# A change to a kernel

A Trainium2 kernel in raw Bass. Each change is traced through the code before it is run; then its result is given, and at the end why.

## The inputs

From the reference program:

~~~python
kernel_name = 'mk_seq_postln_d1_jaxref_r4_79ec0b'
_drawn_inputs = setup_inputs
def setup_inputs(seed: int=0):
    np.random.seed(seed)
    _w = jnp.asarray
    def _L0_attn_setup():
        import jax, jax.numpy as jnp
        import numpy as np
        H = 16
        DK = 128
        DV = 128
        M = 64
        EPS = 1e-05
        CLAMP = 32.0
        ROPE_BASE = 10000.0
        def _rope(x, cos, sin):
            x1, x2 = jnp.split(x, 2, axis=-1)
            return jnp.concatenate([x1 * cos - x2 * sin, x2 * cos + x1 * sin], axis=-1)
        key = jax.random.key(seed)
        ks = jax.random.split(key, 9)
        B, T, D = (1, 512, 512)
        sc = 0.02
        return {'hidden_states': jax.random.normal(ks[0], (B, T, D), jnp.float32), 'Wq': jax.random.normal(ks[1], (H * DK, D), jnp.float32) * sc, 'Wk': jax.random.normal(ks[2], (H * DK, D), jnp.float32) * sc, 'Wv': jax.random.normal(ks[3], (H * DV, D), jnp.float32) * sc, 'Wg': jax.random.normal(ks[4], (H * DV, D), jnp.float32) * sc, 'Wo': jax.random.normal(ks[5], (D, H * DV), jnp.float32) * sc, 'Ws1': jax.random.normal(ks[6], (16, D), jnp.float32) * sc, 'Ws2': jax.random.normal(ks[7], (H * M, 16), jnp.float32) * sc, 'bs2': jnp.zeros((H * M,), jnp.float32), 'g_norm_weight': jnp.ones((DV,), jnp.float32)}
    _L0_attn_in = _L0_attn_setup()
    def _L0_ffn_setup():
        import jax, jax.numpy as jnp
        import numpy as np
        key = jax.random.key(seed)
        k1, k2, k3, k4 = jax.random.split(key, 4)
        B, S, D_IN, D_OUT = (4, 1024, 512, 512)
        x = jax.random.normal(k1, (B, S, D_IN), dtype=jnp.float32)
        weight = jax.random.normal(k2, (D_OUT, D_IN), dtype=jnp.float32) * 0.02
        scale_weight = jax.random.uniform(k3, (D_OUT,), dtype=jnp.float32, minval=0.5, maxval=1.5)
        bias = jax.random.normal(k4, (D_OUT,), dtype=jnp.float32) * 0.02
        return {'x': x, 'weight': weight, 'scale_weight': scale_weight, 'bias': bias}
    _L0_ffn_in = _L0_ffn_setup()
    _d = {'L0_attn_hidden_states': _L0_attn_in['hidden_states'], 'L0_attn_Wq': _L0_attn_in['Wq'], 'L0_attn_Wk': _L0_attn_in['Wk'], 'L0_attn_Wv': _L0_attn_in['Wv'], 'L0_attn_Wg': _L0_attn_in['Wg'], 'L0_attn_Wo': _L0_attn_in['Wo'], 'L0_attn_Ws1': _L0_attn_in['Ws1'], 'L0_attn_Ws2': _L0_attn_in['Ws2'], 'L0_attn_bs2': _L0_attn_in['bs2'], 'L0_attn_g_norm_weight': _L0_attn_in['g_norm_weight'], 'L0_ffn_weight': _L0_ffn_in['weight'], 'L0_ffn_scale_weight': _L0_ffn_in['scale_weight'], 'L0_ffn_bias': _L0_ffn_in['bias']}
    _x0 = _d['L0_attn_hidden_states']
    _d['L0_attn_hidden_states'] = jax.random.normal(jax.random.fold_in(jax.random.key(seed), 1), (4, 512, 512), dtype=_x0.dtype)
    del _x0
    return _d
def setup_inputs(seed=0):
    import zlib
    import numpy as np
    out = dict(_drawn_inputs(seed))
    spreads = {'L0_attn_bs2': (0.0, 0.8), 'L0_attn_g_norm_weight': (1.0, 0.2)}
    factors = {'L0_attn_Wq': 8.0,
     'L0_attn_Wk': 8.0,
     'L0_attn_Ws1': 8.0,
     'L0_attn_Ws2': 8.0,
     'L0_ffn_bias': 3.39}
    for name, (base, spread) in spreads.items():
        noise = np.random.default_rng([zlib.crc32(name.encode()), seed]).standard_normal(out[name].shape)
        drawn = base * np.exp(spread * noise) if base else spread * noise
        out[name] = jnp.asarray(drawn.astype(out[name].dtype))
    for name, factor in factors.items():
        out[name] = (out[name] * factor).astype(out[name].dtype)
    return out
~~~

## The kernel

This version passes the check below. Parts that the changes do not touch are left out, as marked.

~~~python
from contextlib import ExitStack
import concourse.bass as bass
from concourse import mybir
P = 128
BATCH, T, D = 4, 512, 512
HEADS, DK, DV, M = 16, 128, 128, 64
RANK = 16
HG = 4
GROUPS = HEADS // HG
CB = T // P
CHUNKS = BATCH * CB
STEPS = GROUPS * CHUNKS
KT = D // P
F = HG * DK
H = HG * M
CLAMP, EPS = 32.0, 1e-5
SCALE = DK ** -0.5
WQ, WK, WV, WG, WO = range(5)
# ... lines 19 to 30 left out
def gated_slot_attention_block(nc, hs_cols, hs_rows, w_groups, ws1, small_in, ffn_w, ffn_scale, ffn_bias, out):
    with ExitStack() as ctx:
        def sb(name, cols, dt=F32):
# ... lines 34 to 36 left out
        def sem(name):
            return ctx.enter_context(nc.semaphore(name))
        x_dram = nc.dram_tensor("x_scratch", (1 + CHUNKS + STEPS, P, D), F32, kind="Internal").ap()
        w_hi = [sb(f"w_hi{m}", KT * F, F32R) for m in range(4)]
        w_lo = [sb(f"w_lo{m}", KT * F, F32R) for m in range(4)]
        wo_hi, wo_lo = sb("wo_hi", HG * D, F32R), sb("wo_lo", HG * D, F32R)
        w_raw = [sb(f"w_raw{s}", KT * F) for s in range(2)]
# ... lines 44 to 54 left out
        masked, o_sq, kT = [sb(n, F)[:, :] for n in ("masked", "o_sq", "kT")]
        gate = [sb(f"gate{s}", F)[:, :] for s in range(2)]
        kv = [sb(f"kv{s}", 2 * F)[:, :] for s in range(2)]
        prob, okT, s_clip = [sb(n, H)[:, :] for n in ("prob", "okT", "s_clip")]
        es = [sb(f"es{s}", H)[:, :] for s in range(2)]
        hs_raw = [sb(f"hs_raw{s}", KT * P) for s in range(2)]
        hs_hi = [sb(f"hs_hi{s}", KT * 2 * P, F32R) for s in range(2)]
        hs_lo = [sb(f"hs_lo{s}", KT * 2 * P, F32R) for s in range(2)]
        qT = [sb(f"qT{s}", HG * 2 * P) for s in range(2)]
# ... lines 64 to 69 left out
        pT, states, s1 = sb("pT", H), sb("states", 2 * H), sb("s1", H)
        o_gated = sb("o_gated", F)
        oT = sb("oT", 2 * F, F32R)
        oT_hi, oT_lo = oT[:, 0:F], oT[:, F:2 * F]
        ws2_low = oT
        part = [sb(f"part{s}", D) for s in range(2)]
        bank_qv, bank_kg, bank_t, bank_a, bank_c, bank_e = [
# ... lines 77 to 87 left out
        def o_of(h):
            start = 512 * (h % 2) + H + P * (h // 2)
            return bank_wo[:, start:start + P]
        def okT_of(h):
            rows, at = slice(64 * (h % 2), 64 * (h % 2) + 64), H + P * (h // 2)
            return bank_wo[rows, at:at + P]
# ... lines 94 to 101 left out
        x_row, x1, x1T_hi, x1T_lo = [quarters(t) for t in (w_raw[1], w_raw[0], w_hi[2], w_lo[2])]
        x1_bias, y_row, z = [[t[:, :] for t in four] for four in (
            (qT[0][:, 0:D], kv[0][:, 0:D], kv[1][:, 0:D], qT[0][:, D:2 * D]), (kT, kv[0][:, D:2 * D], kv[1][:, D:2 * D], o_sq), (gate[0], gate[1], masked, rope_a))]
        banks_T, banks_ffn = (bank_c, bank_e, bank_a, bank_s), (bank_qv, bank_kg, bank_t, bank_o)
        FIRST, SECOND = 0, 1
        STATS, MEAN_VAR, VAR_EPS, NEG_MEAN, RSTD, SHIFT, ROWS = range(7)
        norms = []
        for name in ("first", "second"):
            four = [sb(f"{name}_norm{s}", 12) for s in range(LAST)]
# ... lines 111 to 117 stand in the diff
        w_in = [sem(f"w_in{s}") for s in range(2)]
        halves_set, ones_set, ws2_made = sem("halves_set"), sem("ones_set"), sem("ws2_made")
        u_mm, u_hi_made, u_made = sem("u_mm"), sem("u_hi_made"), sem("u_made")
        ws1_hi_made, ws1_lo_made = sem("ws1_hi_made"), sem("ws1_lo_made")
        hs_hi_made, hs_lo_made = sem("hs_hi_made"), sem("hs_lo_made")
        w_hi_made, w_lo_made, wk_lo_made, wo_hi_made, wo_lo_made = [
            sem(n) for n in ("w_hi_made", "w_lo_made", "wk_lo_made", "wo_hi_made", "wo_lo_made")]
        q_mm, k_mm, v_mm, g_mm, s_mm, out_mm = [sem(n) for n in ("q_mm", "k_mm", "v_mm", "g_mm", "s_mm", "out_mm")]
        a_mm, okT_mm, w2_mm, o_mm, states_mm, esT_mm = [
            sem(n) for n in ("a_mm", "okT_mm", "w2_mm", "o_mm", "states_mm", "esT_mm")]
        kT_mm, pT_mm, ok_mm, oT_mm, s1_mm = [sem(n) for n in ("kT_mm", "pT_mm", "ok_mm", "oT_mm", "s1_mm")]
        s1_made, k_states_made = sem("s1_made"), sem("k_states_made")
        q_turned, q_summed, k_turned, k_summed = [sem(n) for n in ("q_turned", "q_summed", "k_turned", "k_summed")]
        kT_made, v_made, states_made, a_masked, w2_masked = [
            sem(n) for n in ("kT_made", "v_made", "states_made", "a_masked", "w2_masked")]
        th_made, gate_made, s_clipped, es_made, esT_made, cumsT_made = [
            sem(n) for n in ("th_made", "gate_made", "s_clipped", "es_made", "esT_made", "cumsT_made")]
        ok_scaled, ok_maxed, ok_shifted, prob_made, prob_summed, pT_made = [
            sem(n) for n in ("ok_scaled", "ok_maxed", "ok_shifted", "prob_made", "prob_summed", "pT_made")]
        o_squared, sq_summed, eps_scaled, var_made, rms_made, o_gated_made, o_norm_made = [
            sem(n) for n in ("o_squared", "sq_summed", "eps_scaled", "var_made", "rms_made", "o_gated_made",
                             "o_norm_made")]
        oT_hi_made, oT_lo_made, part_made = sem("oT_hi_made"), sem("oT_lo_made"), sem("part_made")
        bias_in, wf_scaled_made, wf_hi_made, wf_lo_made = [
            sem(n) for n in ("bias_in", "wf_scaled_made", "wf_hi_made", "wf_lo_made")]
        x_in = [sem(f"x_in{s}") for s in range(LAST)]
        z_out = [sem(f"z_out{s}") for s in range(LAST)]
        norm_sems = [[sem(f"{name}_{what}_made") for what in
                      ("stats", "mean_var", "var_eps", "neg_mean", "rstd", "shift", "rows")]
                     for name in ("first", "second")]
        biased_made, x1T_mm, x1T_hi_made, x1T_lo_made, ffn_mm, y_made = [
            sem(n) for n in ("biased_made", "x1T_mm", "x1T_hi_made", "x1T_lo_made", "ffn_mm", "y_made")]
# ... lines 150 to 156 left out
        def all_steps_in_line(body):
            for u in range(GROUPS * BATCH):
                g, b = divmod(u, BATCH)
                last = b == BATCH - 1
                changes = last and g < GROUPS - 1
                for c in range(CB):
                    body(u, g, b, c, changes, CB if changes or not last else CB - 1 - c)
        SLOT = {WQ: 1, WK: 0, WV: 1, WG: 0, WO: 0}
        def wo_in(g, b):
# ... lines 166 to 173 stand in the diff
        def in_pair(pair, j):
            buffer, e = pair_of(j)
            return pair[buffer][:, :].rearrange("p (k e t) -> p k e t", e=2, t=P)[:, :, e, :]
        def tiles_of(ap):
            return ap.rearrange("p (k t) -> p k t", t=P)
        def ws1_of(which):
            return ws1_split[:, :].rearrange("p (k e x) -> p k e x", e=2, x=64)[:, :, which, :]
        def ws1_tiles():
            return ws1_raw[:, :].rearrange("p (k x) -> p k x", x=64)
# ... lines 183 to 189 stand in the diff
            return ap.rearrange("p (h x) -> p h x", h=n)
        def over_heads(ap, n=HG):
            return ap.unsqueeze(1).broadcast_to([P, n, ap.shape[1]])
        def over_columns(ap, n):
            return ap.unsqueeze(2).broadcast_to([P, ap.shape[1], n])
        def last_phase(eng, lag_max, tick, begin=LAST, before=LAST, after={}):
            for t in range(begin, before):
# ... lines 197 to 206 left out
        def kv_of(slot, which):
            return kv[slot].rearrange("p (h e x) -> p h e x", e=2, x=P)[:, :, which, :]
# ... lines 209 to 212 left out
        def _(sp):
            def load_hs(slot, chunk):
                sp.dma_start(hs_raw[slot][:, :], hs_cols[chunk]).then_inc(hs_in[slot], 16)
            def load_x(slot, row):
                sp.dma_start(part[slot][:, :], row).then_inc(part_in[slot], 16)
            def load_w(m, g):
                sp.dma_start(w_raw[SLOT[m]][:, :], w_groups[g, m]).then_inc(w_in[SLOT[m]], 16)
            def w_split(hi, lo):
# ... lines 221 to 249 stand in the diff
                sp.wait_ge(norm_sems[FIRST][ROWS], j + (1 - LAST))
            def step(u, g, b, c, last, left):
                if left == CB - 1:
                    sp.dma_start(w_raw[1][:, :], ffn_w).then_inc(w_in[1], 16)
                    sp.dma_start(scale_row[:, :], ffn_scale.partition_broadcast(P)).then_inc(scale_in, 16)
                if left == 1:
                    sp.wait_ge(wf_hi_made, 1)
                    sp.wait_ge(wf_lo_made, 1)
                    for j in range(LAST):
                        load_row(j, j)
                if not left:
                    sp.wait_ge(k_summed, STEPS)
                    sp.dma_start(bias_row[:, :], ffn_bias.partition_broadcast(P)).then_inc(bias_in, 16)
                i = done(u, c)
                if i + 4 <= STEPS:
                    sp.wait_ge(hs_hi_made, i + 2)
                    sp.wait_ge(hs_lo_made, i + 2)
                    load_hs(c % 2, (i + 3) % CHUNKS)
                if c == 0 and last:
                    load_w(WQ, g + 1)
                if c == 3 and last:
                    sp.wait_ge(wk_lo_made, g + 1)
                    load_w(WG, g + 1)
                if c == 1 and left >= CB:
                    sp.wait_ge(wo_hi_made, u + 1)
                    sp.wait_ge(wo_lo_made, u + 1)
# ... lines 276 to 283 left out
                if stores > 0:
                    sp.wait_ge(stored[(c + 1) % 2], stores * 16)
                row = u * CB + c
                load_x((c + 1) % 2, hs_rows[row] if row < CHUNKS else x_dram[row + 1])
                if row:
                    sp.wait_ge(part_made, row)
                    sp.dma_start(x_dram[row + CHUNKS], part[c % 2][:, :]).then_inc(stored[c % 2], 16)
# ... lines 291 to 297 left out
            sp.wait_ge(part_made, STEPS)
            sp.dma_start(x_dram[STEPS + CHUNKS], part[0][:, :]).then_inc(stored[0], 16)
            for s in range(2):
                sp.wait_ge(stored[s], 16 * LOOP_STORES[s])
            with sp.Fori(2, CHUNKS // LAST) as r:
# ... lines 303 to 305 left out
            for s in range(LAST):
                sp.wait_ge(z_out[s], 16 * CHUNKS // LAST)
        @block.gpsimd
# ... lines 309 to 318 stand in the diff
                pool.tensor_tensor(qT[pair % 2][:, F * half:F * half + F], rope_a[:, :], rope_b[:, :], ALU.add
                                   ).then_inc(q_summed, 1)
# ... lines 321 to 328 stand in the diff
            hs_split(3)
            hs_split(4)
# ... lines 331 to 342 left out
            def o_norm(j):
# ... lines 344 to 347 left out
                pool.tensor_tensor(per_head(o_gated[:, :]), per_head(o_gated[:, :]), over_columns(rms[:, :], DV),
                                   ALU.mult).then_inc(o_norm_made, 1)
            def step(u, g, b, c, last, left):
# ... lines 351 to 357 left out
                if left:
# ... lines 359 to 361 left out
                    if last and c == 2:
                        pool.wait_ge(w_hi_made, g * 4 + 2)
                        pool.tensor_tensor(w_lo[WK][:, :], w_raw[SLOT[WK]][:, :], w_hi[WK][:, :].bitcast(F32),
                                           ALU.subtract).then_inc(wk_lo_made, 1)
# ... lines 366 to 376 left out
        def _(act):
            def copy(dst, src, scale=1.0):
                return act.activation(dst, src, ACT.Copy, scale=scale)
            def u_hi(n, chunks=1):
                act.wait_ge(u_mm, n)
                if n > chunks:
                    act.wait_ge(u_made, n - chunks)
                cols = slice(0, P * chunks)
                act.activation(u_rounded[:, cols], u_acc[:, cols], ACT.Identity, bias=one_row
                               ).then_inc(u_hi_made, chunks)
                copy(u_scaled[:, cols], u_acc[:, cols], u_of_own).then_inc(u_hi_made, chunks)
            def ws2_hi(a, b):
                copy(ws2_low[:, a:b], ws2_raw[:, a:b]).then_inc(ws2_made, 1)
# ... lines 390 to 404 stand in the diff
            def from_bank(dst, src, wait, n, made):
# ... lines 406 to 435 stand in the diff
                act.wait_ge(norm_sems[which][RSTD], j + 1)
                act.activation(shift[:, :], neg_mean[:, :], ACT.Copy, scale=rstd[:, 0:1]
                               ).then_inc(norm_sems[which][SHIFT], 1)
                act.wait_ge(norm_sems[which][SHIFT], j + 1)
                act.activation(dst, src, ACT.Identity, bias=shift[:, 0:1], scale=rstd[:, 0:1]
                               ).then_inc(norm_sems[which][ROWS], 1)
            def turned_x1(j, slot):
                act.wait_ge(x1T_mm, j + 1)
                copy(x1T_hi[slot], banks_T[slot][:, :]).then_inc(x1T_hi_made, 1)
# ... lines 445 to 458 left out
            def step(u, g, b, c, last, left):
                i, n = done(u, c), done(u, c, 1)
                if last and c == 3:
                    w_split(WV, next_raw_in(WV, g))
                if c % 2 and i + 4 <= STEPS:
                    hs_split(i + 3)
                if not left:
                    tick(1, 1)
                if has_low_rank(i):
                    u_hi(i + 3, 2)
                if i > 1:
                    from_bank(oT_hi, bank_t[:, :], oT_mm, i - 1, oT_hi_made)
                if last and c == 1:
                    act.wait_ge(q_mm, i + 2)
                    w_split(WQ, next_raw_in(WQ, g))
                if last and c == 3:
                    w_split(WG, next_raw_in(WG, g))
                if left == CB - 2:
                    act.wait_ge(wf_scaled_made, KT)
                    act.wait_ge(q_mm, STEPS)
                    copy(wf_hi[:, :], w_raw[1][:, :]).then_inc(wf_hi_made, 1)
# ... lines 480 to 483 left out
                if left:
                    exp_s((c + 1) % 2, n)
                    from_bank(kv_of((c + 1) % 2, 1), per_head(bank_qv[:, :]), v_mm, n, v_made)
                if last and c == 2:
                    w_split(WK, next_raw_in(WK, g))
                if c == 0:
# ... lines 490 to 492 left out
                    copy(wo_hi[:, :], w_raw[0][:, :], gn).then_inc(wo_hi_made, 1)
# ... lines 494 to 497 left out
                if left:
                    from_bank(esT[:, :], esT_acc, esT_mm, n, esT_made)
                    act.wait_ge(g_mm, n)
                    act.activation(gate[(c + 1) % 2][:, :], bank_kg[:, :], ACT.Tanh, scale=0.5).then_inc(th_made, 1)
# ... lines 502 to 505 left out
                act.activation(by_parity(o_sq[:, :]), paired(1), ACT.Square).then_inc(o_squared, 1)
                if c < CB - 1:
                    act.wait_ge(states_mm, carried(u, c))
                    copy(state_of(states, 0), state_of(bank_c, 0)).then_inc(k_states_made, 1)
                    copy(state_of(states, 1), state_of(bank_c, 1)).then_inc(states_made, 1)
# ... lines 511 to 515 left out
            last_phase(act, 4, tick, begin=5, before=2 * LAST)
        @block.vector
        def _(dve):
            def minus_hi(dst, src, hi):
                return dve.tensor_tensor(dst, src, hi.bitcast(F32), ALU.subtract)
            def u_lo(n, chunks=1):
                dve.wait_ge(u_hi_made, 2 * n)
                cols = slice(0, P * chunks)
                dve.scalar_tensor_tensor(u_all[:, P * (n - chunks):P * n], u_rounded[:, cols].bitcast(F32), u_of_hi,
                                         u_scaled[:, cols], ALU.mult, ALU.add).then_inc(u_made, chunks)
            def ws2_lo(a, b, n):
# ... lines 527 to 537 stand in the diff
                dve.tensor_tensor(rope_a[:, :].rearrange(halves, x=DK // 2), x,
                                  over_heads(cos_t[:, 64 * chunk:64 * chunk + 64], 2 * HG), ALU.mult)
                sins = sin_t[:, 128 * chunk:128 * chunk + 128]
# ... lines 541 to 545 left out
            def rotate_q(n, bank_in):
                pair, _ = half_of(n)
                at = slice(2 * P * (pair % 2), 2 * P * (pair % 2) + 2 * P)
                dve.wait_ge(q_mm, n)
                two_heads = "p (h t) -> p h t"
                dve.tensor_tensor(rope_a[:, :].rearrange(two_heads, h=2), bank_in[:, :].rearrange(two_heads, h=2),
                                  over_heads(cos_q[:, at], 2), ALU.mult)
                for to, off in ((slice(0, 64), slice(64, P)), (slice(64, P), slice(0, 64))):
                    last = dve.tensor_tensor(rope_b[to, :].rearrange(two_heads, h=2),
                                             bank_in[off, :].rearrange(two_heads, h=2),
                                             sin_q[to, at].unsqueeze(1).broadcast_to([64, 2, 2 * P]), ALU.mult)
                last.then_inc(q_turned, 1)
            def rotate_k(chunk, n):
                dve.wait_ge(k_mm, n)
                if n + 1 <= STEPS:
                    dve.wait_ge(q_summed, n + 1)
                else:
                    dve.wait_ge(k_summed, n - 1)
                rotate(chunk, bank_kg, k_turned, n)
            def w_split(m, n):
                dve.wait_ge(w_hi_made, n)
                minus_hi(w_lo[m][:, :], w_raw[SLOT[m]][:, :], w_hi[m][:, :]).then_inc(w_lo_made, 1)
            def w_split_half(m, n, half):
                dve.wait_ge(w_hi_made, n)
                cols = slice(KT * F // 2 * half, KT * F // 2 * (half + 1))
# ... lines 571 to 573 left out
            def lo(dst, src, hi, hi_made, n, made):
                dve.wait_ge(hi_made, n)
                minus_hi(dst, src, hi).then_inc(made, 1)
# ... lines 577 to 579 left out
            def make_gate(slot, n):
                dve.wait_ge(th_made, n)
                dve.scalar_tensor_tensor(gate[slot][:, :], gate[slot][:, :], 1.0, bank_kg[:, :], ALU.add, ALU.mult
                                         ).then_inc(gate_made, 1)
            def make_enz(slot, n, first):
# ... lines 585 to 587 left out
                for r in range(2):
                    initial = 0.0 if first else cumsT[1 - slot][:, P * r + P - 1:P * r + P]
                    cols = slice(P * r, P * r + P)
                    dve.tensor_tensor_scan(cumsT[slot][:, cols], ones[:, :], esT[:, cols], initial, ALU.mult, ALU.add
# ... lines 592 to 594 left out
            def mask_a(n):
                dve.wait_ge(a_mm, n)
                dve.tensor_tensor(per_head(masked[:, :]), per_head(bank_a[:, :]), over_heads(keep), ALU.mult
# ... lines 598 to 601 left out
                                  keep.unsqueeze(1).unsqueeze(1).broadcast_to([P, 2, 2, P]), ALU.mult
                                  ).then_inc(w2_masked, 1)
            first_lo(WQ)
# ... lines 605 to 625 stand in the diff
                for k in range(KT):
                    cols = slice(D * k, D * k + D)
                    dve.tensor_tensor(w_raw[1][:, cols], w_raw[1][:, cols], scale_row[:, :], ALU.mult
                                      ).then_inc(wf_scaled_made, 1)
            def split_ffn():
                dve.wait_ge(wf_hi_made, 1)
                minus_hi(wf_lo[:, :], w_raw[1][:, :], wf_hi[:, :]).then_inc(wf_lo_made, 1)
# ... lines 633 to 645 left out
            def tick(t, s, split=True):
                first, second, middle = [staged(t, s, lag) for lag in (0, 4, 2)]
                if first[2]:
                    j, slot, _ = first
                    dve.wait_ge(x_in[slot], (j - slot) * (16 // LAST) + 16)
                    stats(FIRST, slot, x_row[slot])
                if second[2]:
                    j, slot, _ = second
# ... lines 654 to 662 left out
                if middle[2] and split:
                    j, slot, _ = middle
# ... lines 665 to 671 left out
            def step(u, g, b, c, last, left):
                i, n = done(u, c), done(u, c, 1)
                if last and c == 3:
                    w_split_half(WV, g * 4 + 3, 0)
                if i + 2 <= STEPS:
                    dve.wait_ge(k_summed, i)
                    rotate_q(i + 2, bank_qv)
                if not left:
                    x1T_split(0, 0)
                dve.wait_ge(okT_mm, i)
                dve.scalar_tensor_tensor(okT, okT_acc, SCALE, enzT[:, :], ALU.mult, ALU.mult).then_inc(ok_scaled, 1)
                if i > 1:
# ... lines 684 to 689 stand in the diff
                dve.tensor_reduce(ok_max[:, :], per_head(ok_acc), AX.X, ALU.max).then_inc(ok_maxed, 1)
                dve.wait_ge(ok_maxed, i)
                dve.tensor_tensor(per_head(prob), per_head(ok_acc), over_columns(ok_max[:, :], M), ALU.subtract
# ... lines 693 to 695 left out
                if left:
                    rotate_k((c + 1) % CB, n)
                    clip(n)
                dve.wait_ge(prob_made, i)
                dve.tensor_reduce(p_sum[:, :], per_head(prob), AX.X, ALU.add).then_inc(prob_summed, 1)
                dve.wait_ge(pT_mm, i)
                dve.tensor_tensor(pT[:, :], bank_t[:, 0:H], enzT[:, :], ALU.mult).then_inc(pT_made, 1)
# ... lines 703 to 708 stand in the diff
                    w_split(WG, g * 4 + 4)
                if left == CB - 1:
# ... lines 711 to 718 left out
                if i > 1:
                    dve.wait_ge(out_mm, i - 1)
                    dve.wait_ge(part_in[c % 2], parts_of(c % 2, u * (CB // 2) + c // 2 + 1) * 16)
                    dve.tensor_tensor(part[c % 2][:, :], bank_a[:, :], part[c % 2][:, :], ALU.add
# ... lines 723 to 732 left out
                dve.tensor_tensor(by_parity(o_gated[:, :]), paired(1), by_parity(gate[c % 2]), ALU.mult
                                  ).then_inc(o_gated_made, 1)
                dve.tensor_reduce(sum_sq[:, :], per_head(o_sq[:, :]), AX.X, ALU.add).then_inc(sq_summed, 1)
                dve.wait_ge(sq_summed, i)
                dve.wait_ge(eps_scaled, i)
                dve.scalar_tensor_tensor(var[:, :], sum_sq[:, :], 4.0 / DV, eps_sum[:, :], ALU.mult, ALU.add
# ... lines 739 to 744 stand in the diff
                                             ALU.mult, ALU.subtract).then_inc(wo_lo_made, 1)
            all_steps_in_line(step)
            def last_oT():
                lo(oT_lo, bank_o[:, :], oT_hi, oT_hi_made, STEPS, oT_lo_made)
            def last_part():
                dve.wait_ge(out_mm, STEPS)
                dve.wait_ge(part_in[0], STEPS // 2 * 16)
                dve.tensor_tensor(part[0][:, :], bank_a[:, :], part[0][:, :], ALU.add).then_inc(part_made, 1)
# ... lines 753 to 756 left out
            last_phase(dve, 4, tick, begin=6, before=2 * LAST)
        @block.tensor
        def _(pe):
            def product(dst, lhs, rhs, start=True, stop=True, **kw):
                for n, (x, y) in enumerate(((lhs[0], rhs[0]), (lhs[0], rhs[1]), (lhs[1], rhs[0]))):
                    mm = pe.matmul(dst, x, y, start=start and n == 0, stop=stop and n == 2, **kw)
                return mm
            def cols(pair, a, n):
                return tuple(t[:, a:a + n] for t in pair)
            def chunk_tile(j, k):
                buffer, e = pair_of(j)
                return cols((hs_hi[buffer], hs_lo[buffer]), 2 * P * k + P * e, P)
            def project_q(n, dst, k):
                pair, half = half_of(n)
                hi, lo = cols((hs_hi[pair % 2], hs_lo[pair % 2]), 2 * P * k, 2 * P)
                for x in range(2):
                    w_cols = slice(F * k + P * (2 * half + x), F * k + P * (2 * half + x) + P)
                    out_cols = dst[:, 2 * P * x:2 * P * x + 2 * P]
                    pe.matmul(out_cols, w_hi[WQ][:, w_cols], hi, start=k == 0 and x == 0, stop=False,
                              skip_group_check=True)
                    pe.matmul(out_cols, w_hi[WQ][:, w_cols], lo, start=False, stop=False, skip_group_check=True)
                    mm = pe.matmul(out_cols, w_lo[WQ][:, w_cols], hi, start=False, stop=k == KT - 1,
                                   skip_group_check=True)
                return mm
# ... lines 781 to 797 left out
            def s2_of(h):
                at = 2 * P * (h // 2) + P
                return states[64 * (h % 2):64 * (h % 2) + 64, at:at + P]
            def qT_of(j, h):
                buffer, e = pair_of(j)
                return qT[buffer][:, 2 * P * h + P * e:2 * P * h + P * e + P]
            def scores(n):
                pe.wait_ge(kT_made, n)
                pe.wait_ge(q_summed, 2 * ((n - 1) // 2) + 2)
                for h in range(HG):
                    mm = pe.matmul(bank_a[:, P * h:P * h + P], kT[:, P * h:P * h + P], qT_of(n, h),
                                   start=True, stop=True)
                mm.then_inc(a_mm, 1)
            def low_rank_pair(n):
                pair, _ = half_of(n)
                for k in range(KT):
                    hi, lo = cols((hs_hi[pair % 2], hs_lo[pair % 2]), 2 * P * k, 2 * P)
                    pe.matmul(u_acc, ws1_split[:, P * k:P * k + P], hi, start=k == 0, stop=False,
                              skip_group_check=True)
# ... lines 817 to 851 stand in the diff
            turn_es(0, 1)
            pe.wait_ge(k_summed, 1)
            transposes(kv[0], apart=2 * P).then_inc(kT_mm, 1)
            pe.wait_ge(q_turned, 2)
            scores(1)
            def ffn(j, slot):
                pe.wait_ge(x1T_lo_made, j + 1)
                for k in range(KT):
                    mm = product(banks_ffn[slot][:, :], cols((x1T_hi[slot], x1T_lo[slot]), P * k, P),
                                 cols((wf_hi, wf_lo), D * k, D), start=k == 0, stop=k == KT - 1)
# ... lines 862 to 874 left out
            def step(u, g, b, c, last, left):
# ... lines 876 to 878 left out
                if i + 2 <= STEPS:
                    pair, _ = half_of(i + 2)
                    pe.wait_ge(hs_hi_made, 2 * pair + 2)
                    pe.wait_ge(hs_lo_made, 2 * pair + 2)
# ... lines 883 to 888 stand in the diff
                if has_low_rank(i):
                    pe.wait_ge(ws1_lo_made, 1)
# ... lines 891 to 900 left out
                for h in range(HG):
                    head = slice(P * h, P * h + P)
                    mm = pe.matmul(okT_of(h), es[now][:, M * h:M * h + M], masked[:, head], start=h < 2,
                                   stop=c == 0, skip_group_check=True)
                if c:
                    for h in range(HG):
                        mm = pe.matmul(okT_of(h), s1[:, M * h:M * h + M], qT_of(i, h), start=False, stop=True,
                                       skip_group_check=True)
                mm.then_inc(okT_mm, 1)
                if i > 1:
                    pe.wait_ge(o_norm_made, i - 1)
                    transposes(o_gated).then_inc(oT_mm, 1)
                if not left:
                    pe.wait_ge(esT_made, i)
                    turn_x1(1, 1)
                if left:
# ... lines 917 to 922 stand in the diff
                    pe.wait_ge(u_hi_made, 2 * (i + 3))
                for r in range(2):
                    mm = pe.transpose(ok_acc[:, P * r:P * r + P], okT[:, P * r:P * r + P], ident)
# ... lines 926 to 929 left out
                if left:
                    if last and c == CB - 1:
                        pe.wait_ge(ws2_made, 6)
                    u_cols = slice(P * (i % CHUNKS), P * (i % CHUNKS) + P)
# ... lines 934 to 936 left out
                        pe.wait_ge(q_turned, i + 2)
                    else:
# ... lines 939 to 944 stand in the diff
                    pe.wait_ge(oT_lo_made, i - 1)
                transposes(prob, HG // 2).then_inc(pT_mm, 1)
# ... lines 947 to 949 left out
                if i > 1:
                    for h in range(HG):
                        mm = product(bank_a[:, :], cols((oT_hi, oT_lo), P * h, P), cols((wo_hi, wo_lo), D * h, D),
# ... lines 953 to 958 left out
                for h in range(HG):
                    rows, at = slice(64 * (h % 2), 64 * (h % 2) + 64), slice(P * (h // 2), P * (h // 2) + P)
                    mm = pe.matmul(w2_of(h), esT[rows, at], pT[rows, at], start=True, stop=True)
                if c:
                    for h in range(HG):
                        rows, at = slice(64 * (h % 2), 64 * (h % 2) + 64), slice(P * (h // 2), P * (h // 2) + P)
                        mm = pe.matmul(o_of(h), pT[rows, at], s2_of(h), start=False, stop=False,
                                       skip_group_check=True)
                mm.then_inc(w2_mm, 1)
                if left:
                    pe.wait_ge(esT_made, i)
                    turn_es(nxt, n)
# ... lines 971 to 976 stand in the diff
                if not left:
                    pe.wait_ge(part_made, i - 1)
                    turn_x1(2, 2)
                pe.wait_ge(w2_masked, i)
                for h in range(HG):
                    head = slice(P * h, P * h + P)
                    mm = pe.matmul(o_of(h), masked[:, head], kv[now][:, 2 * P * h + P:2 * P * h + 2 * P], start=False, stop=True,
                                   skip_group_check=True)
                mm.then_inc(o_mm, 1)
                if c < CB - 1:
                    for h in range(HG):
                        mm = pe.matmul(bank_c[64 * (h % 2):64 * (h % 2) + 64, 2 * P * (h // 2):2 * P * (h // 2) + 2 * P],
                                       es[now][:, M * h:M * h + M], kv[now][:, 2 * P * h:2 * P * h + 2 * P],
                                       start=c == 0 and h < 2, stop=True, skip_group_check=True)
# ... lines 991 to 1021 left out
            last_phase(pe, 2, tick, begin=5, before=2 * LAST, after={5: lambda: pe.wait_ge(part_made, STEPS)})
def kernel(**inputs):
# ... lines 1024 to 1028 left out
    hs = arr("L0_attn_hidden_states").reshape(CHUNKS, P, D)
    hs_cols = hs.reshape(CHUNKS, P, KT, P).transpose(0, 3, 2, 1).reshape(CHUNKS, P, KT * P)
# ... lines 1031 to 1033 left out
    w_groups = np.stack([grouped(arr("L0_attn_" + n)) for n in ("Wq", "Wk", "Wv", "Wg")] + [wo], axis=1)
# ... lines 1035 to 1051 left out
    at = np.arange(P)
# ... lines 1053 to 1085 left out
~~~

## The check

Each version is built for the chip and then run in the instruction-level simulator with its race detector on. The run must end, and the outputs must be finite and agree with the reference within bounds. A version can fail by a data race, a semaphore race, a deadlock, NaN or inf, wrong values, a read of memory that it has not written, or a refusal by the build. The simulator fills memory that was never written with NaN and refuses most reads of bytes that still belong to an earlier tile.

## Change 1, to the kernel above

~~~diff
--- before.py
+++ after.py
@@ -111,7 +111,8 @@
             norms.append([[t[:, a:z] for t in four] for a, z in ((0, 6), (6, 8), (8, 9), (9, 10), (10, 11), (11, 12))])
         const_in, ws1_in, ws2_in, scale_in = sem("const_in"), sem("ws1_in"), sem("ws2_in"), sem("scale_in")
         part_in = [sem(f"part_in{s}") for s in range(2)]
-        first_in = [[sem(f"first_in{s}_{k}") for k in range(KT)] for s in range(2)]
+        first_in = [[sem(f"first_in{m}_{k}") for k in range(KT)] for m in range(4)]
+        first_hs_in = sem("first_hs_in")
         first_hi_made, first_lo_made = sem("first_hi_made"), sem("first_lo_made")
         stored = [sem(f"stored{s}") for s in range(2)]
         hs_in = [sem(f"hs_in{s}") for s in range(2)]
@@ -166,8 +167,12 @@
             return g * 6 + b + 1
         def next_raw_in(m, g):
             return g * 6 + (5 if m == WK else 6) if SLOT[m] == 0 else g * 2 + (1 if m == WQ else 2)
-        def first_quarter(m, k):
-            return slice(F * k, F * k + F), 16 * (1 if m in (WQ, WK) else 2), KT * m + k + 1
+        hs_first = part[0]
+        first_raw = [[w_raw[1][:, F * k:F * k + F] for k in range(KT)], [w_raw[0][:, F * k:F * k + F] for k in range(KT)],
+                     [kv[1][:, 0:F], kv[1][:, F:2 * F], qT[1][:, 0:F], qT[1][:, F:2 * F]],
+                     [o_sq, o_gated[:, :], states[:, :], gate[1]]]
+        def first_cols(k):
+            return slice(F * k, F * k + F)
         FFN_RAW_IN = 2 * GROUPS - 1
         def pair_of(j):
             return (j - 1) // 2 % 2, (j - 1) % 2
@@ -183,7 +188,7 @@
         def has_low_rank(i):
             return i % 2 == 1 and i + 3 <= CHUNKS
         def hs_loaded(j):
-            return 16 * ((j - 1) // 2 + 1)
+            return 16 * ((j - 1) // 2 + (1 if j % 2 == 0 else 0))
         def half_of(n):
             return (n - 1) // 2, (n - 1) % 2
         def per_head(ap, n=HG):
@@ -221,29 +226,29 @@
                 sp.wait_ge(w_hi_made, hi)
                 sp.wait_ge(w_lo_made, lo)
             def load_first(m, k):
-                cols, _, _ = first_quarter(m, k)
-                sp.dma_start(w_raw[SLOT[m]][:, cols], w_groups[0, m][:, cols]).then_inc(first_in[SLOT[m]][k], 16)
-            load_hs(0, 0)
+                sp.dma_start(first_raw[m][k], w_groups[0, m][:, first_cols(k)]).then_inc(first_in[m][k], 16)
+            sp.dma_start(hs_first[:, :], hs_cols[0]).then_inc(first_hs_in, 16)
+            load_first(WQ, 0)
             load_hs(1, 1)
-            for k in (0, 2):
-                load_first(WQ, k)
+            load_first(WQ, 2)
             for k in range(KT):
                 load_first(WK, k)
             sp.dma_start(small[:, 0:TABLE_COLS], small_in[:, 0:TABLE_COLS]).then_inc(const_in, 16)
             sp.dma_start(ws1_raw[:, :], ws1).then_inc(ws1_in, 16)
             for k in range(KT):
-                sp.wait_ge(first_lo_made, KT * WQ + k + 1)
                 load_first(WV, k)
             sp.dma_start(small[:, TABLE_COLS:], small_in[:, TABLE_COLS:]).then_inc(ws2_in, 16)
             for k in range(KT):
-                sp.wait_ge(first_lo_made, KT * WK + k + 1)
                 load_first(WG, k)
-            for slot in range(2):
-                sp.wait_ge(hs_lo_made, slot + 1)
-                sp.wait_ge(u_mm, slot + 1)
-                load_hs(slot, slot + 2)
-            sp.wait_ge(first_lo_made, KT * WG + KT)
+            load_hs(0, 2)
+            sp.wait_ge(q_mm, 2)
+            sp.wait_ge(u_mm, 2)
+            sp.wait_ge(hs_lo_made, 2)
+            load_hs(1, 3)
+            sp.wait_ge(k_mm, 1)
+            sp.wait_ge(first_lo_made, KT * WK + KT)
             load_w(WO, 0)
+            sp.wait_ge(g_mm, 1)
             def load_row(j, s):
                 sp.dma_start(x_row[s], x_dram[j + (1 + STEPS)]).then_inc(x_in[s], 16)
             def row_free(j):
@@ -309,10 +314,10 @@
         def _(pool):
             pool.memset(minus_half[:, :], -0.5).then_inc(halves_set, 1)
             pool.memset(ones[:, :], 1.0).then_inc(ones_set, 1)
-            def hs_split(j):
+            def hs_split(j, counted=1):
                 pool.wait_ge(hs_hi_made, j)
                 pool.tensor_tensor(in_pair(hs_lo, j), tiles_of(hs_raw[(j - 1) % 2][:, :]),
-                                   in_pair(hs_hi, j).bitcast(F32), ALU.subtract).then_inc(hs_lo_made, 1)
+                                   in_pair(hs_hi, j).bitcast(F32), ALU.subtract).then_inc(hs_lo_made, counted)
             def q_sum(n):
                 pair, half = half_of(n)
                 pool.wait_ge(q_turned, n)
@@ -321,8 +326,7 @@
             def k_sum(slot, n):
                 pool.wait_ge(k_turned, n)
                 pool.tensor_tensor(kv_of(slot, 0), per_head(rope_a[:, :]), per_head(rope_b[:, :]), ALU.add).then_inc(k_summed, 1)
-            hs_split(1)
-            hs_split(2)
+            hs_split(2, 2)
             q_sum(1)
             q_sum(2)
             k_sum(0, 1)
@@ -390,15 +394,14 @@
                 copy(ws2_raw[:, a:b], ws2_raw[:, a:b], w_of_own).then_inc(ws2_made, 1)
             def first_hi(m):
                 for k in range(KT):
-                    cols, loaded, _ = first_quarter(m, k)
-                    act.wait_ge(first_in[SLOT[m]][k], loaded)
-                    copy(w_hi[m][:, cols], w_raw[SLOT[m]][:, cols]).then_inc(first_hi_made, 1)
+                    act.wait_ge(first_in[m][k], 16)
+                    copy(w_hi[m][:, first_cols(k)], first_raw[m][k]).then_inc(first_hi_made, 1)
             def w_split(m, loads):
                 act.wait_ge(w_in[SLOT[m]], 16 * loads)
                 copy(w_hi[m][:, :], w_raw[SLOT[m]][:, :]).then_inc(w_hi_made, 1)
-            def hs_split(j):
+            def hs_split(j, counted=1):
                 act.wait_ge(hs_in[(j - 1) % 2], hs_loaded(j))
-                copy(in_pair(hs_hi, j), tiles_of(hs_raw[(j - 1) % 2][:, :])).then_inc(hs_hi_made, 1)
+                copy(in_pair(hs_hi, j), tiles_of(hs_raw[(j - 1) % 2][:, :])).then_inc(hs_hi_made, counted)
             def exp_s(slot, n):
                 act.wait_ge(s_clipped, n)
                 act.activation(es[slot][:, :], s_clip[:, :], ACT.Exp).then_inc(es_made, 1)
@@ -406,30 +409,29 @@
                 act.wait_ge(wait, n)
                 copy(dst, src).then_inc(made, 1)
             for k in (1, 3):
-                cols, _, _ = first_quarter(WQ, k)
-                act.dma_start(w_raw[SLOT[WQ]][:, cols], w_groups[0, WQ][:, cols]).then_inc(first_in[SLOT[WQ]][k], 16)
+                act.dma_start(first_raw[WQ][k], w_groups[0, WQ][:, first_cols(k)]).then_inc(first_in[WQ][k], 16)
             act.wait_ge(halves_set, 1)
             copy(sum_sq[:, :], minus_half[:, :])
-            hs_split(1)
-            hs_split(2)
+            hs_split(2, 2)
             first_hi(WQ)
             first_hi(WK)
             act.wait_ge(const_in, 16)
-            u_hi(1)
-            u_hi(2)
             first_hi(WV)
             act.wait_ge(ws2_in, 16)
             ws2_hi(0, H)
+            u_hi(1)
+            act.wait_ge(ws1_in, 16)
+            copy(ws1_of(0), ws1_tiles()).then_inc(ws1_hi_made, 1)
             first_hi(WG)
+            u_hi(2)
+            hs_split(3)
             exp_s(0, 1)
-            copy(ws1_of(0), ws1_tiles()).then_inc(ws1_hi_made, 1)
-            hs_split(3)
-            hs_split(4)
             from_bank(kv_of(0, 1), per_head(bank_qv[:, :]), v_mm, 1, v_made)
             act.wait_ge(g_mm, 1)
             act.activation(gate[0][:, :], bank_kg[:, :], ACT.Tanh, scale=0.5).then_inc(th_made, 1)
             from_bank(esT[:, :], esT_acc, esT_mm, 1, esT_made)
             from_bank(kT[:, :], bank_t[:, :], kT_mm, 1, kT_made)
+            hs_split(4)
             ws2_hi(H, GROUPS * H)
             def rows(which, j, slot, src, dst):
                 neg_mean, rstd, shift = [norms[which][k][slot] for k in (NEG_MEAN, RSTD, SHIFT)]
@@ -527,11 +529,11 @@
                 dve.wait_ge(ws2_made, n)
                 dve.scalar_tensor_tensor(ws2_part[:, a:b], ws2_low[:, a:b].bitcast(F32), w_of_hi,
                                          ws2_raw[:, a:b], ALU.mult, ALU.add).then_inc(ws2_made, 1)
-            def first_lo(m):
-                for k in range(KT):
-                    cols, _, quarters_made = first_quarter(m, k)
-                    dve.wait_ge(first_hi_made, quarters_made)
-                    minus_hi(w_lo[m][:, cols], w_raw[SLOT[m]][:, cols], w_hi[m][:, cols]).then_inc(first_lo_made, 1)
+            def first_lo(m, begin=0, end=KT):
+                for k in range(begin, end):
+                    dve.wait_ge(first_hi_made, KT * m + k + 1)
+                    minus_hi(w_lo[m][:, first_cols(k)], first_raw[m][k], w_hi[m][:, first_cols(k)]
+                             ).then_inc(first_lo_made, 1)
             def rotate(chunk, bank_in, turned, n):
                 halves = "p (r x) -> p r x"
                 x = bank_in[:, :].rearrange(halves, x=DK // 2)
@@ -605,21 +607,21 @@
             first_lo(WK)
             dve.wait_ge(const_in, 16)
             rotate_q(1, bank_qv)
+            first_lo(WV, 0, 1)
             dve.wait_ge(q_summed, 1)
             rotate_q(2, bank_a)
             u_lo(1)
+            first_lo(WV, 1, 2)
+            rotate_k(0, 1)
+            ws2_lo(0, H, 2)
             u_lo(2)
-            first_lo(WV)
-            ws2_lo(0, H, 2)
-            rotate_k(0, 1)
             clip(1)
-            first_lo(WG)
+            first_lo(WV, 2, 4)
+            dve.wait_ge(ws1_hi_made, 1)
+            minus_hi(ws1_of(1), ws1_tiles(), ws1_of(0)).then_inc(ws1_lo_made, 1)
             make_enz(0, 1, True)
             make_gate(0, 1)
             mask_a(1)
-            dve.wait_ge(ws1_hi_made, 1)
-            minus_hi(ws1_of(1), ws1_tiles(), ws1_of(0)).then_inc(ws1_lo_made, 1)
-            ws2_lo(H, GROUPS * H, 5)
             def scale_ffn():
                 dve.wait_ge(w_in[1], 16 * FFN_RAW_IN)
                 dve.wait_ge(scale_in, 16)
@@ -684,6 +686,8 @@
                     lo(oT_lo, bank_t[:, :], oT_hi, oT_hi_made, i - 1, oT_lo_made)
                 if has_low_rank(i):
                     u_lo(i + 3, 2)
+                if i == 1:
+                    first_lo(WG, 0, 2)
                 if last and c == 3:
                     w_split_half(WV, g * 4 + 3, 1)
                 dve.wait_ge(ok_mm, i)
@@ -703,6 +707,8 @@
                 dve.wait_ge(prob_summed, i)
                 dve.scalar_tensor_tensor(eps_sum[:, :], p_sum[:, :], 4 * EPS, p_sum[:, :], ALU.mult, ALU.mult
                                          ).then_inc(eps_scaled, 1)
+                if i == 1:
+                    first_lo(WG, 2, 4)
                 if last and c == 1:
                     w_split(WQ, g * 4 + 1)
                 if last and c == 3:
@@ -739,6 +745,8 @@
                                          ).then_inc(var_made, 1)
                 if left:
                     mask_a(n)
+                if i == 1:
+                    ws2_lo(H, GROUPS * H, 5)
                 if c == 0:
                     dve.wait_ge(wo_hi_made, u + 1)
                     dve.scalar_tensor_tensor(wo_lo[:, :], w_raw[0][:, :], gn, wo_hi[:, :].bitcast(F32),
@@ -817,35 +825,41 @@
                     mm = pe.matmul(u_acc[0:64, :], ws1_split[:, P * k:P * k + 64], lo, start=False,
                                    stop=k == KT - 1, skip_group_check=True)
                 mm.then_inc(u_mm, 2)
-            def low_rank(slot):
+            def low_rank(hs):
                 for k in range(KT):
                     mm = pe.matmul(u_acc[64 * (k % 2):64 * (k % 2) + 64, 0:P], ws1_raw[:, 64 * k:64 * k + 64],
-                                   hs_raw[slot][:, P * k:P * k + P], start=k < 2, stop=k >= 2, skip_group_check=True)
+                                   hs[:, P * k:P * k + P], start=k < 2, stop=k >= 2, skip_group_check=True)
                 mm.then_inc(u_mm, 1)
             def first_project(m, dst):
                 for k in range(KT):
-                    pe.wait_ge(first_lo_made, KT * m + k + 1)
-                    mm = product(dst[:, :], chunk_tile(1, k), cols((w_hi[m], w_lo[m]), F * k, F),
-                                 start=k == 0, stop=k == KT - 1)
+                    pe.wait_ge(first_in[m][k], 16)
+                    mm = pe.matmul(dst[:, :], hs_first[:, P * k:P * k + P], first_raw[m][k], start=k == 0,
+                                   stop=k == KT - 1)
                 return mm
-            pe.wait_ge(hs_hi_made, 2)
-            pe.wait_ge(hs_lo_made, 2)
+            pe.wait_ge(first_hs_in, 16)
             for k in range(KT):
-                pe.wait_ge(first_lo_made, KT * WQ + k + 1)
-                for n, dst in ((1, bank_qv), (2, bank_a)):
-                    mm = project_q(n, dst, k)
-                    if k == KT - 1:
-                        mm.then_inc(q_mm, 1)
+                pe.wait_ge(first_in[WQ][k], 16)
+                for e, hs in enumerate((hs_first, hs_raw[1])):
+                    if k == 0 and e == 1:
+                        pe.wait_ge(hs_in[1], hs_loaded(2))
+                    for n, dst in ((1, bank_qv), (2, bank_a)):
+                        for x in range(2):
+                            head = slice(P * (2 * (n - 1) + x), P * (2 * (n - 1) + x) + P)
+                            at = P * (2 * x + e)
+                            mm = pe.matmul(dst[:, at:at + P], first_raw[WQ][k][:, head], hs[:, P * k:P * k + P],
+                                           start=k == 0 and at == 0, stop=k == KT - 1, skip_group_check=True)
+                        if k == KT - 1 and e == 1:
+                            mm.then_inc(q_mm, 1)
             first_project(WK, bank_kg).then_inc(k_mm, 1)
             pe.wait_ge(ws1_in, 16)
-            low_rank(0)
-            pe.wait_ge(u_hi_made, 2)
-            low_rank(1)
+            low_rank(hs_first)
             pe.wait_ge(const_in, 16)
             pe.wait_ge(q_turned, 1)
             first_project(WV, bank_qv).then_inc(v_mm, 1)
+            pe.wait_ge(u_hi_made, 2)
+            low_rank(hs_raw[1])
             pe.wait_ge(ws2_made, 3)
-            pe.wait_ge(u_made, 2)
+            pe.wait_ge(u_made, 1)
             pe.matmul(slots_acc, u_all[:, 0:P], ws2_part[:, 0:H], start=True, stop=True).then_inc(s_mm, 1)
             pe.wait_ge(k_turned, 1)
             first_project(WG, bank_kg).then_inc(g_mm, 1)
@@ -883,6 +897,8 @@
                     pe.wait_ge(v_made, i)
                     if last and c == 2:
                         w_ready(g * 4 + 1, g * 3 + 1)
+                    if i == 1:
+                        pe.wait_ge(first_lo_made, KT * WQ + KT)
                     for k in range(KT):
                         mm = project_q(i + 2, bank_qv, k)
                     mm.then_inc(q_mm, 1)
@@ -917,6 +933,8 @@
                     pe.wait_ge(gate_made, i)
                     if last and c == CB - 1:
                         pe.wait_ge(wk_lo_made, g + 1)
+                    if i == 1:
+                        pe.wait_ge(first_lo_made, KT * WK + KT)
                     project(WK, bank_kg, n).then_inc(k_mm, 1)
                 pe.wait_ge(ok_scaled, i)
                 if has_low_rank(i):
@@ -939,6 +957,8 @@
                         pe.wait_ge(v_made, i)
                     if last and c == CB - 1:
                         w_ready(g * 4 + 3, g * 3 + 2)
+                    if i == 1:
+                        pe.wait_ge(first_lo_made, KT * WV + KT)
                     project(WV, bank_qv, n).then_inc(v_mm, 1)
                 pe.wait_ge(prob_made, i)
                 if i > 1:
@@ -971,6 +991,8 @@
                     pe.wait_ge(k_turned, n)
                     if last and c == CB - 1:
                         w_ready(g * 4 + 4, g * 3 + 3)
+                    if i == 1:
+                        pe.wait_ge(first_lo_made, KT * WG + KT)
                     project(WG, bank_kg, n).then_inc(g_mm, 1)
                     pe.wait_ge(k_summed, n)
                     transposes(kv[nxt], apart=2 * P).then_inc(kT_mm, 1)
~~~

### Trace

1. Hunks in order.
 - Semaphores: `first_in` becomes 4x4, `first_hs_in` is new.
 - `hs_first = part[0]`. `first_raw` puts WQ in `w_raw[1]`, WK in `w_raw[0]`, WV in `kv[1]` and `qT[1]`, WG in `o_sq`, `o_gated`, `states`, `gate[1]`.
 - `hs_loaded(j)`: odd j counts one load fewer.
 - SP: the first loads lose their waits; new waits precede `load_hs(1, 3)` and `load_w(WO, 0)`.
 - Pool and ACT: `hs_split(2, 2)` replaces splits 1 and 2. The ACT prologue is reordered.
 - DVE: `first_lo` takes a range; the prologue is reordered; WG halves and `ws2_lo(H, GROUPS * H, 5)` move into step 1.
 - PE: the first projections multiply raw fp32. The slots matmul waits `u_made` 1, not 2. Four `first_lo_made` waits enter step 1.

2. Shapes. `part[0]` has D = 512 = KT*P columns. `kv[1]` has 2F = 1024, `qT[1]` has HG*2*P = 1024, `states` has 2H = 512 = F; `o_sq`, `o_gated`, `gate[1]` have F. Every slice fits. Lists defined with `[:, :]` are APs, and the new slices treat them so. The raw matmuls take SBUF fp32 on both sides, at most 512 output columns, into PSUM: legal.

3. `hs_in` counts. `hs_in[0]` first rises for chunk j=3: `16 * (1 + 0)` = 16. `hs_in[1]`: j=2 wants 16, j=4 wants 32. j=5 wants 32 on slot 0, its second load there. The counts agree.

4. Is chunk 1 of `hs_hi[0]`, now never split, read? Pair 0 of Q is done raw; step 1 calls `project_q(3)`, pair 1. `project(WK, bank_kg, 2)` needs chunk 2, which is split. Chunk 1 of low rank reads `hs_first`. The slot's next writer is j=5. Not read.

5. First Q on PE. For k=0, e=0, x=0, at=0 starts the bank. x=1 gives at=256; e=1 gives 128 and 384; all find clear bits and overwrite. k=1..3 accumulate. Column `P * (2 * x + e)` matches the `2 * P * x` plus (e t) layout of `project_q`, and weight head `2 * (n - 1) + x` matches `2 * half + x`. `q_mm` rises once for n=1 and once for n=2, at e=1, k=3. The PSUM page of the Trainium skill supports one start per bank followed by overwrites.

6. Reuse of raw buffers. `load_hs(1, 3)` overwrites `hs_raw[1]`: readers are PE Q (`q_mm` 2), PE low rank (`u_mm` 2), and ACT and Pool splits (`hs_lo_made` 2). `load_w(WO, 0)` overwrites `w_raw[0]`: `k_mm` 1 and `first_lo_made` 8. `part[0]` is last read by the WG product, and SP waits `g_mm` 1 before its steps. Closed.

7. WV in `kv[1]`/`qT[1]`. Pool `k_sum` for n=2 waits `k_turned` 2, which DVE signals in step 1 after all of `first_lo(WV)`; `q_sum(3)` waits `q_turned` 3 likewise. ACT writes the v half after `v_mm` 2, which PE issues after waiting `first_lo_made` 12. Closed by those waits.

8. WG buffers. DVE reads `o_sq` and `o_gated` in `first_lo(WG, 0, 2)`, `states` and `gate[1]` in `first_lo(WG, 2, 4)`, both in step 1 before the w2 mask. ACT's Square uses `o_mm` products, and PE waits `w2_masked` 1 before them; the `states` copies wait `states_mm`, which is later still. The tanh into `gate[1]` follows `g_mm` 2, gated by `first_lo_made` 16. `o_gated` is overwritten by DVE later, behind its wait for `o_squared` 1, which follows `w2_masked` 1. Closed.

9. Deadlock? PE: Q, K, low rank, V, `u_hi_made` 2, low rank 2, slots, G. ACT reaches `u_hi(1)` after WV quarters and `ws2_in`, all loaded without waits. `u_hi(2)` needs `u_mm` 2 and `u_made` 1; DVE's `u_lo(1)` comes before `u_lo(2)`. `hs_split(4)` needs `load_hs(1, 3)`, which waits only `q_mm`, `u_mm`, `hs_lo_made` at 2. No cycle.

10. `ws2_made`: ACT gives 1, 2; DVE 3; ACT 4, 5; DVE 6. Could ACT's fourth meet PE's wait for 3? `ws2_hi(H, ...)` follows `exp_s(0, 1)`, which waits for the clip after `s_mm`, itself after 3. No.

11. Slots after `u_made` 1: ACT's `u_hi(2)` may still be reading `u_acc` while PE writes `slots_acc`. Whether they share a bank stands in left-out lines; undecided. Chunk 2 of `u_all` is made by `u_lo(2)` before `mask_a(1)` on DVE.

12. Moved `ws2_lo(H, GROUPS * H, 5)`. It reads `ws2_low[:, 256:1024]`, and `ws2_low = oT`. ACT step 2 runs `from_bank(oT_hi, bank_t[:, :], oT_mm, i - 1, oT_hi_made)`, writing `oT[:, 0:512]`. Columns 256:512 are common. What holds ACT back until DVE has read?

13. ACT's step 2 lines before that write are printed: `hs_split(5)` waits `hs_in[0]` 32, fed by SP's step 1, whose `hs_hi_made` and `hs_lo_made` waits of 3 come earlier. Then `oT_mm` 1 is awaited. PE signals it after `o_norm_made` 1. Pool's norm rests on `var_made` 1, which DVE signals before `ws2_lo`. The okT matmul needs `masked`, produced by `mask_a(2)`, also issued before `ws2_lo`. After `ws2_lo`, DVE signals `ws2_made` 6, `wo_lo_made` 1 and `q_turned` 4. PE waits on `ws2_made` 6 only at the last batch; the output product that needs `wo_lo` comes after the transposes of `o_gated`.

14. The remaining route is Pool: if `q_sum(4)` precedes the norm of step 1 in Pool's queue, `q_turned` 4 would order it. Those Pool step lines are left out. In the old code `ws2_lo` stood in DVE's prologue, so every step-1 signal covered it; the move removes that cover.

15. The other new accesses close. The printed waits leave the DVE read of `oT[:, 256:512]` in step 1 and ACT's write of it in step 2 unordered. That is a write after read between two engines, with no printed semaphore between them. A hidden Pool order could supply one, so the forecast of a data race is held with moderate confidence.

Verdict before the run: it fails with a data race (chance of passing: 45 in 100).

### Result

The version failed with a data race.

~~~text
RaceCondition: Single-core race (core 0)
WRITE(oT) without proper synchronization with prior op READ(oT) which is DVE instruction #59, but this WRITE is only synchronized with DVE instructions through #58.
Prior Instruction I-3297 : DVE TensorScalarPtr wait:S[ws2_made]>=5 out=[dt.float32r@ws2_part_set+256:[[1024, 128], [1, 768]]] in=[dt.float32@oT_set+256:[[1024, 128], [1, 768]], dt.float32@small_ops_set+2053:[[3078, 128], [1, 1]], dt.float32@small_ops_set+2310:[[3078, 128], [1, 768]]] op0=AluOpType.mult reverse0=False op1=AluOpType.add reverse1=False apply_transpose=False is_tensor_scalar_addr=False is_scalar_tensor_tensor=True is_tensor_tensor_scan=False negate_second_output=False  update:S[ws2_made]++1
Current Instruction I-1538 : ACT Activation wait:S[oT_mm]>=1 out=[dt.float32r@oT_set:[[1024, 128], [1, 512]]] in=[dt.float32@bank_t_set:[[512, 128], [1, 512]], 0, 1, 0] func=ActivationFunctionType.Copy  update:S[oT_hi_made]++1
~~~

## Trying a fix

Step 12 found it, and step 15 forecast it. DVE #59, I-3297, is the moved `ws2_lo` reading `oT` from column 256; ACT I-1538, waiting `oT_mm` 1, overwrites columns 0 to 511. ACT is covered only through DVE #58 and needs `ws2_made` 6.

~~~diff
--- before.py
+++ after.py
@@ -470,4 +470,6 @@
                     u_hi(i + 3, 2)
                 if i > 1:
+                    if i == 2:
+                        act.wait_ge(ws2_made, 6)
                     from_bank(oT_hi, bank_t[:, :], oT_mm, i - 1, oT_hi_made)
                 if last and c == 1:
~~~

Six is the final `ws2_made` count, raised by the DVE read itself, so ACT's first `oT_hi` write follows it; the `oT_lo` write follows through `oT_hi_made`. The read needs count 5 from ACT's prologue, and `mask_a(2)` before it already precedes `oT_mm` 1, so no cycle is expected. A later fault, or the undecided overlap of `u_acc` and `slots_acc`, remains the main risk. Chance of passing: 87 in 100.

The patched version passed the check.

The run confirms that waiting for `ws2_made` 6 before ACT's first `oT_hi` write ends the reported race, with no deadlock and values in bounds; the patched version was not run on a chip. It cures the fault: the count includes the DVE read's own increment. Every moved line stays; ACT gives up only the freedom to start that copy before the read ends. The forecast's word on `mask_a(2)` leans on left-out PE waits.

## Why change 1 failed

The deciding rule is in the Trainium skill's overview: engines run in parallel, synchronise only through semaphores, and unsynced access to the same memory is a real hazard. Before the change the read stood in DVE's prologue, ahead of every DVE step, so step-1 signals covered it. A chip can be harmed: a late read would take `oT` values for the copy of `ws2_raw` in `ws2_low`. No chip run shows it.

The trace in hindsight. The forecast was right; steps 12 to 15 decided it, naming the exact pair and the shared columns 256:512. Step 12's question is answered by the message: nothing holds ACT past the DVE instruction before the read. Step 14's doubt, a `q_sum(4)` ahead of the norm in Pool's left-out lines, is settled: no such cover existed for this write. Step 8 leans on left-out lines for ACT's `o_mm` wait, for DVE's `o_squared` wait and for the place of the w2 mask on DVE, and the patched version leaves that code as it is. Step 11 rested on left-out bank lines; the patched version keeps that order unchanged and passed the simulator.

To carry over. When a read of an aliased buffer (`ws2_low = oT`) is moved later on its engine, find the next writer of the shared columns and check that its waits, directly or through a chain of other engines' waits, rest on an increment made by the read itself or by a later compute instruction or drain of the reading engine.
